# A change to a kernel

A Trainium2 kernel in raw Bass. Each change is traced through the code before it is run; then its result is given, and at the end why.

## The inputs

The reference program's inputs, by name, type and shape:

~~~text
L0_attn_inputs: float32 [4, 1024, 256]
L0_attn_attn_mask: bool [256, 256]
L0_attn_Wq: float32 [256, 256]
L0_attn_bq: float32 [256]
L0_attn_Wk: float32 [256, 256]
L0_attn_bk: float32 [256]
L0_attn_Wv: float32 [256, 256]
L0_attn_bv: float32 [256]
L0_attn_Wo: float32 [256, 256]
L0_attn_bo: float32 [256]
L0_attn_ln1_g: float32 [256]
L0_attn_ln1_b: float32 [256]
L0_attn_W1: float32 [256, 1024]
L0_attn_b1: float32 [1024]
L0_attn_W2: float32 [1024, 256]
L0_attn_b2: float32 [256]
L0_attn_ln2_g: float32 [256]
L0_attn_ln2_b: float32 [256]
L0_ffn_router_w: float32 [8, 256]
L0_ffn_expert_fc: float32 [8, 256, 1024]
L0_ffn_expert_proj: float32 [8, 256, 1024]
~~~

## The kernel

This version passes the check below. Parts that the changes do not touch are left out, as marked.

~~~python
from contextlib import ExitStack
import concourse.bass as bass
from concourse import mybir
ALU = mybir.AluOpType
ACT = mybir.ActivationFunctionType
F32 = mybir.dt.float32
I32 = mybir.dt.int32
AX_X, AX_XY = mybir.AxisListType.X, mybir.AxisListType.XY
P = 128
B, L, D = 4, 1024, 256
TOK = B * L
H, DH = 16, 16
F = 1024
E, HD = 8, 1024
EPS_FLOW, EPS_LN = 1e-6, 1e-5
KT = D // P
T = 512
NC = T // P
G = TOK // T
GPB = L // T
NT = TOK // P
FT = F // P
HPT = P // DH
ROW = D + 4
SLOTS = NT + E - 1
FE = HD // P
UNDER_FFN = 3
NO_TOKEN = 1 << 20
class Event:
    def __init__(self, sem, per):
        self.sem, self.per = sem, per
    def wait(self, eng, g, k):
        value = g * self.per + k
        if not isinstance(value, int) or value > 0:
            eng.wait_ge(self.sem, value)
EVENTS = {
# ... lines 37 to 41 left out
    "hg": NC, "h1": NC, "h1b": NC,
    "h1t": 2, "h1tc": 2, "w1": FT, "gelu": FT, "w2": FT, "r2": NC, "bs2": NC, "ba2": NC, "ve2": NC, "rs2": NC,
    "n2": NC, "lg2": NC, "l2": NC, "r3": NC, "bs3": NC, "ba3": NC, "ve3": NC, "rs3": NC, "xn": NC, "xr": NC,
    "xrt": NC, "xrtc": NC, "lgm": NC, "lg": NC,
}
SCHEDULE = [
    ("a_proj", 0), ("b_turn", 0), ("b_ffn", 0), ("a_dots1", 0), ("b_ffn", 1), ("a_share1", 0), ("b_ffn", 2),
    ("b_ffn", 3), ("a_dots2", 0), ("b_ffn", 4), ("a_comp", 0), ("a_share2", 0), ("b_ffn", 5), ("a_pairs", 0),
    ("b_ffn", 6), ("a_mix", 0), ("b_ffn", 7), ("a_pairs", 1), ("b_ffn", 8), ("b_tail", 0), ("a_mix", 1),
    ("b_tail", 1), ("a_pairs", 2), ("b_route", 0), ("b_tail", 2), ("a_mix", 2), ("b_logit", 0), ("b_route", 1),
    ("b_tail", 3), ("a_pairs", 3), ("b_logit", 1), ("b_route", 2), ("b_tail", 4), ("a_mix", 3), ("b_logit", 2),
    ("b_route", 3), ("b_logit", 3),
]
def all_groups(eng, steps):
    def beside(ga, half, gb):
        for name, i in SCHEDULE:
            if name in steps:
                if name[0] == "a" and ga is not None:
                    steps[name](ga, half, i)
                if name[0] == "b" and gb is not None:
                    steps[name](gb, 1 - half, i)
    beside(0, 0, None)
    beside(1, 1, 0)
    with eng.Fori(1, G // 2) as i:
        beside(i * 2, 0, i * 2 - 1)
        beside(i * 2 + 1, 1, i * 2)
    beside(None, 0, G - 1)
def build(nc, x_d, xT_d, wqkvo_d, bq_d, bk_d, bv_d, bo_d, g1_d, be1_d, w1_d, b1_d, w2_d, b2_d, g2_d, be2_d,
          rw_d, fc_d, pj_d, out_d):
    ctx = ExitStack()
    with ctx:
        def sb(name, shape, dt=F32, stack=ctx):
            return stack.enter_context(nc.sbuf_tensor(name, shape, dt))
        def sem(name):
            return ctx.enter_context(nc.semaphore(name))
        ident = sb("ident", [P, P])
        upto = sb("upto", [P, P])
        before = sb("before", [P, P])
        ones = sb("ones", [P, P])
        xr = sb("xr", [P, NT, ROW])
        logits = sb("logits", [P, NT, E])
        minus_half = sb("minus_half", [P, 1])
        early, early_i = sb("early", [P, E]), sb("early_i", [P, E], I32)
        tile_at, tile_at_i = sb("tile_at", [P, SLOTS]), sb("tile_at_i", [P, SLOTS], I32)
        part1 = ExitStack()
        def s1(name, shape, dt=F32):
            return sb(name, shape, dt, part1)
        w1 = s1("w1s", [P, KT, F])
        w2 = s1("w2s", [P, FT, D])
        rw = s1("rw", [P, KT, E])
# ... lines 92 to 95 left out
        h1b = s1("h1b", [P, 2, NC, D])
        h1T = s1("h1T", [P, KT, T])
        hT = s1("hT", [P, 2, T])
        r2, n2, lg2, l2, r3, xn = (s1(n, [P, 2, D]) for n in ("r2", "n2", "lg2", "l2", "r3", "xn"))
# ... lines 100 to 102 left out
        xrT = s1("xrT", [P, KT, P])
        empty = s1("empty", [P, ROW])
# ... lines 105 to 116 left out
        xT = s1("xT", [P, 2, KT, T])
# ... lines 118 to 140 left out
        def s2(name, shape, dt=F32):
            return sb(name, shape, dt, part2)
        xs = s2("xs", [P, 3, ROW])
# ... lines 144 to 147 left out
        res, y = s2("res", [P, 3, D]), s2("y", [P, 3, D])
        mst, mmv = s2("mst", [P, 3, 6]), s2("mmv", [P, 3, 2])
        mvare, mrstd = s2("mvare", [P, 3, 1]), s2("mrstd", [P, 3, 1])
        best, first = s2("best", [P, NT]), s2("first", [P, NT])
        hit, key, onehot = (s2(n, [P, NT, E]) for n in ("hit", "key", "onehot"))
        total, upto_tile = s2("total", [P, NT, E]), s2("upto_tile", [P, NT, E])
        count_i, filled = s2("count_i", [P, E], I32), s2("filled", [P, E])
        end, begin_at = s2("end", [P, E]), s2("begin_at", [P, E])
        place = s2("place", [P, NT, E])
        place_own, slot_f = s2("place_own", [P, NT, E]), s2("slot_f", [P, NT])
        slot = s2("slot", [P, NT], I32)
        passed, expert_f = s2("passed", [P, SLOTS, E]), s2("expert_f", [P, SLOTS])
        expert = s2("expert", [P, SLOTS], I32)
        fc = s2("fc", [P, 3, KT, HD])
        pj = s2("pj", [P, E, FE, D])
        part2.close()
        bank = [ctx.enter_context(nc.psum_tensor(f"bank{n}", [P, 512], F32)) for n in range(8)]
        pa, ps0, ps1, pm, pc, pb, po0, po1 = bank
        SUMS, CARRY = 0, 128
        BANK4 = [pa, ps0, ps1, pm]
        PAIR4 = [ps0, ps1, pa, pc]
        xs_d = nc.dram_tensor("routed_rows", [SLOTS * P, ROW], F32, kind="Internal").ap()
        ev = {name: Event(sem(name), per) for name, per in EVENTS.items()}
        S = {name: ev[name].sem for name in ev}
        weights_in, tables_in = sem("weights_in"), sem("tables_in")
        xT_in, x_in = [sem("xT_in0"), sem("xT_in1")], [sem("x_in0"), sem("x_in1")]
# ... lines 174 to 176 left out
        cleared = sem("cleared")
        experts_in = [sem(f"expert{e}_in") for e in range(E)]
        fc_in = [sem(f"fc_in{n}") for n in range(3)]
        scattered, gone = sem("scattered"), sem("gone")
        rt = sem("routing_step")
        sums_up = sem("sums_up")
        xs_in = [sem(f"xs_in{n}") for n in range(3)]
        y_out = [sem(f"y_out{n}") for n in range(3)]
        M = {name: Event(sem("m_" + name), per) for name, per in {
# ... lines 186 to 188 left out
        def apart(eng):
            eng.sem_inc(apart_sem, 1)
        def chunk(c):
            return slice(c * P, (c + 1) * P)
        def row(g, c):
            if isinstance(g, int):
                return xr[:, g * NC + c, 0:D]
            return xr[:, bass.ds(g * NC + c, 1), 0:D].rearrange("p a d -> p (a d)")
        def values(c, n):
            return vpad[:, c:c + n].rearrange("p c j (e k) -> p c (j e) k", e=2)[:, :, :, 0:DH]
        def diag(c):
            return vpad[:, c].rearrange("p j (e k) -> p j e k", e=2)[:, :, :, 0:DH]
        @block.sync
        def _(sp):
# ... lines 203 to 205 left out
            def load_xT(g, half):
                if not isinstance(g, int):
                    ev["proj"].wait(sp, g - 2, 6)
                sp.dma_start(xT[:, half], xT_d[:, :, g * T:g * T + T] if isinstance(g, int) else
                             xT_d[:, :, bass.ds(g * T, T)]).then_inc(xT_in[half], 16)
            def load_x(g, half):
                if not isinstance(g, int):
                    ev["r3"].wait(sp, g - 2, NC)
                src = x_d[:, g * NC:g * NC + NC] if isinstance(g, int) else x_d[:, bass.ds(g * NC, NC)]
                sp.dma_start(x[:, half], src).then_inc(x_in[half], 16)
# ... lines 216 to 223 left out
            sp.dma_start(rw[:], rw_d.rearrange("(k p) n -> p k n", p=P)).then_inc(tables_in, 16)
            load_xT(1, 1)
            load_x(1, 1)
            sp.wait_ge(cleared, 1)
            for a in range(3):
                n = SLOTS // 3
                sp.dma_start(xs_d.rearrange("(s p) r -> p s r", p=P)[:, a * n:a * n + n, :],
                             empty[:].unsqueeze(1).broadcast_to([P, n, ROW])).then_inc(gone, 16)
            with sp.Fori(1, G // 2) as i:
                for half in range(2):
                    load_xT(i * 2 + half, half)
                    load_x(i * 2 + half, half)
            def load_expert(e):
                sp.dma_start(pj[:, e], pj_d[e].rearrange("(k p) n -> p k n", p=P)).then_inc(experts_in[e], 16)
            ev["h1"].wait(sp, G - 1, NC)
            for e in range(UNDER_FFN, E):
                load_expert(e)
            for name in ("h1b", "l2", "xr", "lg"):
                ev[name].wait(sp, G - 1, NC)
            for e in range(UNDER_FFN):
                load_expert(e)
# ... lines 245 to 253 left out
            def load_rows(t, s):
                j = t * 3 + s
                if not isinstance(t, int):
                    M["res"].wait(sp, j - 3, 1)
                    apart(sp)
                src = xs_d[j * P:j * P + P, :] if isinstance(j, int) else xs_d[bass.ds(j * P, P), :]
                sp.dma_start(xs[:, s], src).then_inc(xs_in[s], 16)
            sp.wait_ge(rt, R_DONE)
            for s in range(3):
                load_up(0, s)
            sp.wait_ge(scattered, 16 * NT)
            for s in range(3):
                load_rows(0, s)
            with sp.Fori(1, SLOTS // 3) as t:
# ... lines 268 to 273 left out
        def _(pe):
            pe.wait_ge(weights_in, 16 * 4)
            pe.wait_ge(masks_done, 1)
            pe.wait_ge(vector_ready, TABLES)
            wq, wk, wv, wo = (wqkvo[:, n] for n in range(4))
            def project(g, half, _):
                pe.wait_ge(xT_in[half], (g - half) * 8 + 16)
                for n, w in enumerate((wq, wq, wk, wk)):
                    m = n % 2
                    if n == 0:
                        ev["r1"].wait(pe, g - 1, NC)
                    if n == 1:
                        ev["sttmp"].wait(pe, g - 1, NC)
                    if n == 2:
                        ev["sm"].wait(pe, g - 1, 4 * NC)
                    if n == 3:
                        ev["xatc"].wait(pe, g - 1, NC)
                    for k in range(KT):
                        last = nc.tensor.matmul(BANK4[n][:], w[:, k, chunk(m)], xT[:, half, k, :],
                                                start=(k == 0), stop=(k == KT - 1))
                    last.then_inc(S["proj"], 1)
                for n in range(2):
                    ev["sig"].wait(pe, g, n + 1)
                    for c in range(2):
                        for k in range(KT):
                            last = nc.tensor.matmul(BANK4[n][:, c * D:c * D + D], xT[:, half, k, chunk(2 * n + c)],
                                                    wv[:, k, :], start=(k == 0), stop=(k == KT - 1))
                    last.then_inc(S["proj"], 1)
            def dots(g, ready, done):
                ev[ready].wait(pe, g, 2)
                for c in range(NC):
# ... lines 305 to 314 left out
            def dots1(g, half, _):
                dots(g, "dot1", "hs1")
# ... lines 317 to 399 left out
            def ffn(g, half, f):
# ... lines 401 to 409 left out
                if f > 0:
                    ev["gelu"].wait(pe, g, f)
                    if f == 1:
                        ev["r2"].wait(pe, g - 1, NC)
                        ev["lg"].wait(pe, g - 1, NC)
                    for c in range(NC):
                        last = nc.tensor.matmul((po0, po1)[c // 2][:, (c % 2) * D:(c % 2) * D + D],
                                                hT[:, (f - 1) % 2, chunk(c)], w2[:, f - 1, :],
# ... lines 418 to 428 left out
            def logit(g, half, c):
                ev["xrtc"].wait(pe, g, c + 1)
                ev["r2"].wait(pe, g, 2)
                ev["lg"].wait(pe, g, c)
                for m in range(KT):
                    last = nc.tensor.matmul(po0[:, 0:E], xrT[:, m, :],
                                            rw[:, m, :], start=(m == 0), stop=(m == KT - 1))
                last.then_inc(S["lgm"], 1)
            pe.wait_ge(tables_in, 16 * 10)
            all_groups(pe, {"a_proj": project, "a_dots1": dots1, "a_share1": share1, "a_dots2": dots2,
                            "a_comp": comp_carry, "a_share2": share2, "a_pairs": pairs, "a_mix": mix,
                            "b_turn": turn, "b_ffn": ffn, "b_route": route, "b_logit": logit})
            pe.wait_ge(rt, R_ONEHOT)
            flat = onehot[:].rearrange("p t e -> p (t e)")
            nc.tensor.matmul(pa[:, 0:NT * E], before[:], flat, start=True, stop=True)
            nc.tensor.matmul(ps0[:, 0:NT * E], ones[:], flat, start=True, stop=True).then_inc(sums_up, 1)
            h_bank, x_bank, o_bank = (ps0, ps1), pa, pb
            def turn_rows(t, s):
                j = t * 3 + s
                pe.wait_ge(xs_in[s], t * 16 + 16)
                M["xsT"].wait(pe, j - 1, 1)
                for m in range(KT):
                    last = nc.tensor.transpose(x_bank[:, chunk(m)], xs[:, s, chunk(m)], ident[:])
                last.then_inc(M["turned"].sem, 1)
# ... lines 453 to 471 left out
                    last = nc.tensor.matmul(o_bank[:, 0:D], actT[:, s, f, :], pj[:, bass.ds(own, 1), f, :].rearrange("p a n -> p (a n)"),
                                            start=(f == 0), stop=(f == FE - 1))
                last.then_inc(M["down"].sem, 1)
            pe.wait_ge(rt, R_DONE)
            for e in range(E):
                pe.wait_ge(experts_in[e], 16)
            turn_rows(0, 0)
# ... lines 479 to 496 left out
        def _(act):
            act.wait_ge(weights_in, 16 * 4)
            act.wait_ge(tables_in, 16 * 10)
            def squash(g, half, _):
                for n in range(4):
                    ev["proj"].wait(act, g, n + 1)
                    dst, bias, m = (qT, bq, n) if n < 2 else (kT, bk, n - 2)
                    nc.scalar.activation(dst[:, m, :], BANK4[n][:], ACT.Sigmoid, bias=bias[:, m:m + 1])\
                        .then_inc(S["sig"], 1)
# ... lines 506 to 540 left out
                    .then_inc(S["gelu"], 1)
            def take_row(g, half, c):
                ev["xn"].wait(act, g, c + 1)
                nc.scalar.activation(row(g, c), xn[:, c % 2], ACT.Copy).then_inc(S["xr"], 1)
                ev["xrt"].wait(act, g, c + 1)
                ev["lgm"].wait(act, g, c)
                nc.scalar.activation(xrT[:].rearrange("p a b -> p (a b)"), pb[:, 0:D], ACT.Copy)\
                    .then_inc(S["xrtc"], 1)
            all_groups(act, {"a_proj": squash, "a_dots2": exps,
                             "a_share2": split_q, "a_pairs": take_k, "a_mix": take_x, "b_turn": take_h, "b_ffn": gelu,
                             "b_route": take_row})
# ... lines 552 to 569 left out
        def _(pool):
            made = [0]
            def make(ins):
                made[0] += 1
                ins.then_inc(masks, 1)
                pool.wait_ge(masks, made[0])
# ... lines 576 to 613 left out
            make(nc.gpsimd.memset(total_ex[:], 0.0))
            make(nc.gpsimd.iota(early_i[:], [[1, E]], base=-E, channel_multiplier=0))
            make(nc.gpsimd.tensor_copy(early[:], early_i[:]))
            make(nc.gpsimd.iota(tile_at_i[:], [[P, SLOTS]], base=0, channel_multiplier=0))
            make(nc.gpsimd.tensor_copy(tile_at[:], tile_at_i[:]))
            make(nc.gpsimd.memset(vpad[:], 0.0))
            pool.sem_inc(masks_done, 1)
            make(nc.gpsimd.iota(xr[:].bitcast(I32)[:, :, D:ROW], [[P, NT], [0, ROW - D]], base=0,
                                channel_multiplier=1))
            make(nc.gpsimd.memset(empty[:, 0:D], 0.0))
            make(nc.gpsimd.memset(empty[:].bitcast(I32)[:, D:ROW], NO_TOKEN))
            pool.sem_inc(cleared, 1)
            pool.wait_ge(tables_in, 16 * 10)
            def add_bo(g, half, _):
                pool.wait_ge(x_in[half], (g - half) * 8 + 16)
                ev["r1"].wait(pool, g - 1, NC)
                nc.gpsimd.tensor_tensor(xb[:], x[:, half], bo[:].unsqueeze(1).broadcast_to([P, NC, D]), ALU.add)\
                    .then_inc(S["xb"], 1)
# ... lines 632 to 643 left out
                nc.gpsimd.tensor_tensor(h1b[:, half, c], h1[:, half, c], b2[:], ALU.add).then_inc(S["h1b"], 1)
# ... lines 645 to 656 left out
                nc.gpsimd.tensor_tensor(l2[:, c % 2], lg2[:, c % 2], be2[:], ALU.add).then_inc(S["l2"], 1)
# ... lines 658 to 661 left out
                    apart(pool)
                    nc.gpsimd.tensor_scalar(qm[:, 1, m], cc[:, 0, m], parity[:, 1:2], None, ALU.mult)\
                        .then_inc(S["qm1"], 1)
            all_groups(pool, {"a_proj": add_bo, "a_share2": split_q, "a_mix": norm1, "b_tail": norm2})
            pool.wait_ge(rt, R_DONE)
            pool.wait_ge(gone, 16 * 3)
            for t in range(NT):
                nc.gpsimd.indirect_dma_start(
                    out=xs_d, out_offset=bass.IndirectOffsetOnAxis(ap=slot[:, t:t + 1], axis=0),
                    in_=xr[:, t, :], in_offset=None).then_inc(scattered, 16)
            def store(t, s):
                M["vare"].wait(pool, t * 3 + s, 1)
                nc.gpsimd.tensor_tensor(mrstd[:, s], mvare[:, s], minus_half[:], ALU.pow).then_inc(M["rstd"].sem, 1)
                M["y"].wait(pool, t * 3 + s, 1)
# ... lines 676 to 683 left out
        def _(dve):
            dve.wait_ge(masks_done, 1)
            made = [0]
            def make(ins):
                made[0] += 1
                ins.then_inc(vector_ready, 1)
                dve.wait_ge(vector_ready, made[0])
# ... lines 691 to 712 left out
            def dot(w, other, done):
                flat = cc[:, w].rearrange("p m t -> p (m t)")
                nc.vector.scalar_tensor_tensor(flat, other[:].rearrange("p m t -> p (m t)"), EPS_FLOW, flat,
                                               ALU.add, ALU.mult).then_inc(S[done], 1)
            def begin(g, half, _):
                ev["sig"].wait(dve, g, 4)
                ev["upd"].wait(dve, g - 1, NC)
                for w in range(2):
                    for m in range(KT):
                        scan(cc[:, w, m], (kT, qT)[w][:, m], EPS_FLOW if half == 0 else
                             carry1[:, 2 * w + m:2 * w + m + 1], "scan1")
                ev["scan1"].wait(dve, g, 4)
                nc.vector.tensor_copy(carry1[:].unsqueeze(2), cc[:, :, :, T - 1:T].rearrange("p w m t -> p (w m) t"))\
                    .then_inc(S["carry1"], 1)
                ev["carry1"].wait(dve, g, 1)
                dot(0, qT, "dot1")
                dot(1, kT, "dot1")
                for n in range(2):
                    ev["proj"].wait(dve, g, 5 + n)
                    nc.vector.tensor_tensor(values(2 * n, 2), BANK4[n][:].rearrange("p (c h d) -> p c h d", c=2, d=DH),
                                            bv[:].rearrange("p (h d) -> p h d", d=DH).unsqueeze(1).broadcast_to(
                                                [P, 2, H, DH]), ALU.add).then_inc(S["v"], 1)
# ... lines 735 to 821 left out
            def tail(g, half, c):
# ... lines 823 to 830 left out
                if c > 0:
# ... lines 832 to 836 left out
                    ev["xr"].wait(dve, g, d - 1)
                    ev["xrt"].wait(dve, g, d - 1)
                    norm(g, d + 1, 2, r3[:, d % 2], xn[:, d % 2], d, "xn")
            def take_logits(g, half, c):
                ev["lgm"].wait(dve, g, c + 1)
                at = logits[:, g * NC + c, :] if isinstance(g, int) else logits[:, bass.ds(g * NC + c, 1), :]\
                    .rearrange("p a e -> p (a e)")
                nc.vector.tensor_copy(at, po0[:, 0:E])\
                    .then_inc(S["lg"], 1)
            all_groups(dve, {"a_proj": begin, "a_dots1": share1, "a_share1": scaled, "a_dots2": conserve,
                             "a_comp": scale_q, "a_share2": scaled_q, "a_pairs": pairs, "a_mix": mix,
                             "b_tail": tail, "b_logit": take_logits})
            steps = [0]
            def step(ins):
                steps[0] += 1
                ins.then_inc(rt, 1)
                dve.wait_ge(rt, steps[0])
            def over_e(tile):
                return tile[:].unsqueeze(2).broadcast_to([P, NT, E])
            def over_t(tile):
                return tile[:].unsqueeze(1).broadcast_to([P, NT, E])
            ev["lg"].wait(dve, G - 1, NC)
            ev["lgm"].wait(dve, G - 1, NC)
            step(nc.vector.tensor_reduce(best[:], logits[:], AX_X, ALU.max))
            step(nc.vector.tensor_tensor(hit[:], logits[:], over_e(best), ALU.is_equal))
            step(nc.vector.tensor_tensor(key[:], hit[:], over_t(early), ALU.mult))
            step(nc.vector.tensor_reduce(first[:], key[:], AX_X, ALU.min))
            step(nc.vector.tensor_tensor(onehot[:], over_t(early), over_e(first), ALU.is_equal))
            assert steps[0] == R_ONEHOT
            dve.wait_ge(sums_up, 1)
            step(nc.vector.tensor_copy(total[:].rearrange("p t e -> p (t e)"), ps0[:, 0:NT * E]))
            for e in range(E):
                step(nc.vector.tensor_tensor_scan(upto_tile[:, :, e], ones[:, 0:NT], total[:, :, e], 0.0,
                                                  ALU.mult, ALU.add))
            step(nc.vector.tensor_scalar(count_i[:], upto_tile[:, NT - 1, :], float(P - 1), None, ALU.add))
            step(nc.vector.tensor_scalar(count_i[:], count_i[:], 7, 7, ALU.arith_shift_right,
                                         ALU.logical_shift_left))
            step(nc.vector.tensor_copy(filled[:], count_i[:]))
            step(nc.vector.tensor_tensor_scan(end[:], ones[:, 0:E], filled[:], 0.0, ALU.mult, ALU.add))
            step(nc.vector.tensor_tensor(begin_at[:], end[:], filled[:], ALU.subtract))
            step(nc.vector.tensor_tensor(place[:], upto_tile[:], total[:], ALU.subtract))
            step(nc.vector.tensor_tensor(place[:], place[:], over_t(begin_at), ALU.add))
            step(nc.vector.tensor_tensor(place[:], pa[:, 0:NT * E].rearrange("p (t e) -> p t e", e=E), place[:],
                                         ALU.add))
            step(nc.vector.tensor_tensor(place_own[:], place[:], onehot[:], ALU.mult))
            step(nc.vector.tensor_reduce(slot_f[:], place_own[:], AX_X, ALU.add))
            step(nc.vector.tensor_copy(slot[:], slot_f[:]))
            step(nc.vector.tensor_tensor(passed[:], tile_at[:].unsqueeze(2).broadcast_to([P, SLOTS, E]),
                                         end[:].unsqueeze(1).broadcast_to([P, SLOTS, E]), ALU.is_ge))
            step(nc.vector.tensor_reduce(expert_f[:], passed[:], AX_X, ALU.add))
            step(nc.vector.tensor_scalar(expert[:], expert_f[:], float(E - 1), None, ALU.min))
            assert steps[0] == R_DONE
            def square(t, s):
                j = t * 3 + s
                for n, src in enumerate((ps0, ps1)):
                    M["relu"].wait(dve, j, n + 1)
                    M["down"].wait(dve, j - 3, 1)
                    nc.vector.tensor_tensor(actT[:, s, 4 * n:4 * n + 4, :].rearrange("p f t -> p (f t)"), src[:],
                                            relu[:, n], ALU.mult).then_inc(M["act"].sem, 1)
            def finish(t, s):
                j = t * 3 + s
                M["down"].wait(dve, j, 1)
                dve.wait_ge(xs_in[s], t * 16 + 16)
                if not isinstance(t, int) or t > 0:
                    dve.wait_ge(y_out[s], t * 16)
                    apart(dve)
                nc.vector.tensor_copy(token[:, s:s + 1], xs[:, s, D:D + 1].bitcast(I32)).then_inc(M["token"].sem, 1)
                nc.vector.tensor_tensor(res[:, s], pb[:, 0:D], xs[:, s, 0:D], ALU.add).then_inc(M["res"].sem, 1)
                M["res"].wait(dve, j, 1)
                nc.vector.bn_stats(mst[:, s], res[:, s]).then_inc(M["stats"].sem, 1)
                M["stats"].wait(dve, j, 1)
                apart(dve)
                nc.vector.bn_aggr(mmv[:, s], mst[:, s]).then_inc(M["aggr"].sem, 1)
                M["aggr"].wait(dve, j, 1)
                nc.vector.tensor_scalar(mvare[:, s], mmv[:, s, 1:2], EPS_LN, None, ALU.add)\
                    .then_inc(M["vare"].sem, 1)
                M["rstd"].wait(dve, j, 1)
                nc.vector.tensor_scalar(y[:, s], res[:, s], mmv[:, s, 0:1], mrstd[:, s], ALU.subtract, ALU.mult)\
                    .then_inc(M["y"].sem, 1)
# ... lines 916 to 924 left out
                    finish(t, s)
            finish(SLOTS // 3 - 1, 2)
TABLES = 3 + 4 + 1 + 2 * 5
R_ONEHOT = 5
R_DONE = R_ONEHOT + 1 + E + 11 + 3
_INS = ["x", "xT", "wqkvo", "bq", "bk", "bv", "bo", "g1", "be1", "w1", "b1", "w2", "b2", "g2", "be2", "rw", "fc", "pj"]
def kernel(**inputs):
    import numpy as np
# ... lines 933 to 936 left out
    def columns(vector):
        return vector.reshape(-1, P).T
# ... lines 939 to 952 left out
    args = [nc.dram_tensor(n, arrays[n].shape, mybir.dt.from_np(arrays[n].dtype), kind="ExternalInput").ap()
            for n in arrays]
    out = nc.dram_tensor("out_rows", [TOK, D], F32, kind="ExternalOutput").ap()
# ... lines 956 to 959 left out
~~~

## The check

Each version is built for the chip and then run in the instruction-level simulator with its race detector on. The run must end, and the outputs must be finite and agree with the reference within bounds. A version can fail by a data race, a semaphore race, a deadlock, NaN or inf, wrong values, a read of memory that it has not written, or a refusal by the build. The simulator fills memory that was never written with NaN and refuses most reads of bytes that still belong to an earlier tile.

## Change 1, to the kernel above

~~~diff
--- before.py
+++ after.py
@@ -26,6 +26,7 @@
 FE = HD // P
 UNDER_FFN = 3
 NO_TOKEN = 1 << 20
+BEFORE_ANY = 2 * NC * 16
 class Event:
     def __init__(self, sem, per):
         self.sem, self.per = sem, per
@@ -42,30 +43,32 @@
     "hg": NC, "h1": NC, "h1b": NC,
     "h1t": 2, "h1tc": 2, "w1": FT, "gelu": FT, "w2": FT, "r2": NC, "bs2": NC, "ba2": NC, "ve2": NC, "rs2": NC,
     "n2": NC, "lg2": NC, "l2": NC, "r3": NC, "bs3": NC, "ba3": NC, "ve3": NC, "rs3": NC, "xn": NC, "xr": NC,
-    "xrt": NC, "xrtc": NC, "lgm": NC, "lg": NC,
+    "xrt": NC, "xrtc": NC, "lgm": NC, "choose": 5, "count": 1, "place": 3, "acc": 1, "slot": 1, "scattered": 16 * NC,
 }
 SCHEDULE = [
-    ("a_proj", 0), ("b_turn", 0), ("b_ffn", 0), ("a_dots1", 0), ("b_ffn", 1), ("a_share1", 0), ("b_ffn", 2),
+    ("a_proj", 0), ("c_count", 0), ("a_proj", 1), ("a_proj", 2), ("a_proj", 3), ("a_proj", 4), ("a_proj", 5),
+    ("b_turn", 0), ("b_ffn", 0), ("a_dots1", 0), ("b_ffn", 1), ("a_share1", 0), ("b_ffn", 2),
     ("b_ffn", 3), ("a_dots2", 0), ("b_ffn", 4), ("a_comp", 0), ("a_share2", 0), ("b_ffn", 5), ("a_pairs", 0),
     ("b_ffn", 6), ("a_mix", 0), ("b_ffn", 7), ("a_pairs", 1), ("b_ffn", 8), ("b_tail", 0), ("a_mix", 1),
     ("b_tail", 1), ("a_pairs", 2), ("b_route", 0), ("b_tail", 2), ("a_mix", 2), ("b_logit", 0), ("b_route", 1),
     ("b_tail", 3), ("a_pairs", 3), ("b_logit", 1), ("b_route", 2), ("b_tail", 4), ("a_mix", 3), ("b_logit", 2),
-    ("b_route", 3), ("b_logit", 3),
+    ("b_route", 3), ("b_logit", 3), ("b_choose", 0),
 ]
+LAG = {"a": 0, "b": 1, "c": 2}
 def all_groups(eng, steps):
-    def beside(ga, half, gb):
+    def period(n, half):
         for name, i in SCHEDULE:
             if name in steps:
-                if name[0] == "a" and ga is not None:
-                    steps[name](ga, half, i)
-                if name[0] == "b" and gb is not None:
-                    steps[name](gb, 1 - half, i)
-    beside(0, 0, None)
-    beside(1, 1, 0)
+                g = n - LAG[name[0]]
+                if not isinstance(n, int) or 0 <= g < G:
+                    steps[name](g, half ^ (LAG[name[0]] & 1), i)
+    period(0, 0)
+    period(1, 1)
     with eng.Fori(1, G // 2) as i:
-        beside(i * 2, 0, i * 2 - 1)
-        beside(i * 2 + 1, 1, i * 2)
-    beside(None, 0, G - 1)
+        period(i * 2, 0)
+        period(i * 2 + 1, 1)
+    period(G, 0)
+    period(G + 1, 1)
 def build(nc, x_d, xT_d, wqkvo_d, bq_d, bk_d, bv_d, bo_d, g1_d, be1_d, w1_d, b1_d, w2_d, b2_d, g2_d, be2_d,
           rw_d, fc_d, pj_d, out_d):
     ctx = ExitStack()
@@ -78,8 +81,13 @@
         upto = sb("upto", [P, P])
         before = sb("before", [P, P])
         ones = sb("ones", [P, P])
-        xr = sb("xr", [P, NT, ROW])
-        logits = sb("logits", [P, NT, E])
+        xrow = sb("xrow", [P, 2, NC, ROW])
+        best, first = sb("best", [P, NC]), sb("first", [P, NC])
+        hit, key, onehot = (sb(n, [P, NC, E]) for n in ("hit", "key", "onehot"))
+        place, place_own, slot_f = sb("place", [P, NC, E]), sb("place_own", [P, NC, E]), sb("slot_f", [P, NC])
+        slot = sb("slot", [P, 2, NC], I32)
+        acc, begin_at = sb("acc", [P, E]), sb("begin_at", [P, E])
+        begin_i = sb("begin_i", [P, E], I32)
         minus_half = sb("minus_half", [P, 1])
         early, early_i = sb("early", [P, E]), sb("early_i", [P, E], I32)
         tile_at, tile_at_i = sb("tile_at", [P, SLOTS]), sb("tile_at_i", [P, SLOTS], I32)
@@ -148,25 +156,21 @@
         res, y = s2("res", [P, 3, D]), s2("y", [P, 3, D])
         mst, mmv = s2("mst", [P, 3, 6]), s2("mmv", [P, 3, 2])
         mvare, mrstd = s2("mvare", [P, 3, 1]), s2("mrstd", [P, 3, 1])
-        best, first = s2("best", [P, NT]), s2("first", [P, NT])
-        hit, key, onehot = (s2(n, [P, NT, E]) for n in ("hit", "key", "onehot"))
-        total, upto_tile = s2("total", [P, NT, E]), s2("upto_tile", [P, NT, E])
         count_i, filled = s2("count_i", [P, E], I32), s2("filled", [P, E])
-        end, begin_at = s2("end", [P, E]), s2("begin_at", [P, E])
-        place = s2("place", [P, NT, E])
-        place_own, slot_f = s2("place_own", [P, NT, E]), s2("slot_f", [P, NT])
-        slot = s2("slot", [P, NT], I32)
+        end, unused = s2("end", [P, E]), s2("unused", [P, E])
         passed, expert_f = s2("passed", [P, SLOTS, E]), s2("expert_f", [P, SLOTS])
-        expert = s2("expert", [P, SLOTS], I32)
+        skipped, over = s2("skipped", [P, SLOTS, E]), s2("over", [P, SLOTS])
+        expert, at_tile = s2("expert", [P, SLOTS], I32), s2("at_tile", [P, SLOTS], I32)
         fc = s2("fc", [P, 3, KT, HD])
         pj = s2("pj", [P, E, FE, D])
         part2.close()
         bank = [ctx.enter_context(nc.psum_tensor(f"bank{n}", [P, 512], F32)) for n in range(8)]
         pa, ps0, ps1, pm, pc, pb, po0, po1 = bank
         SUMS, CARRY = 0, 128
+        EARLIER, TOTAL = NC * E, 2 * NC * E
         BANK4 = [pa, ps0, ps1, pm]
         PAIR4 = [ps0, ps1, pa, pc]
-        xs_d = nc.dram_tensor("routed_rows", [SLOTS * P, ROW], F32, kind="Internal").ap()
+        xs_d = nc.dram_tensor("routed_rows", [(E * NT + 1) * P, ROW], F32, kind="Internal").ap()
         ev = {name: Event(sem(name), per) for name, per in EVENTS.items()}
         S = {name: ev[name].sem for name in ev}
         weights_in, tables_in = sem("weights_in"), sem("tables_in")
@@ -177,9 +181,9 @@
         cleared = sem("cleared")
         experts_in = [sem(f"expert{e}_in") for e in range(E)]
         fc_in = [sem(f"fc_in{n}") for n in range(3)]
-        scattered, gone = sem("scattered"), sem("gone")
+        ids_next = sem("ids_next")
+        gone = sem("gone")
         rt = sem("routing_step")
-        sums_up = sem("sums_up")
         xs_in = [sem(f"xs_in{n}") for n in range(3)]
         y_out = [sem(f"y_out{n}") for n in range(3)]
         M = {name: Event(sem("m_" + name), per) for name, per in {
@@ -190,10 +194,8 @@
             eng.sem_inc(apart_sem, 1)
         def chunk(c):
             return slice(c * P, (c + 1) * P)
-        def row(g, c):
-            if isinstance(g, int):
-                return xr[:, g * NC + c, 0:D]
-            return xr[:, bass.ds(g * NC + c, 1), 0:D].rearrange("p a d -> p (a d)")
+        def wait_scattered(eng, g):
+            eng.wait_ge(S["scattered"], BEFORE_ANY + (g - 1) * NC * 16)
         def values(c, n):
             return vpad[:, c:c + n].rearrange("p c j (e k) -> p c (j e) k", e=2)[:, :, :, 0:DH]
         def diag(c):
@@ -224,21 +226,28 @@
             sp.dma_start(rw[:], rw_d.rearrange("(k p) n -> p k n", p=P)).then_inc(tables_in, 16)
             load_xT(1, 1)
             load_x(1, 1)
+            tiles_d = xs_d.rearrange("(s p) r -> p s r", p=P)
+            def empty_tiles(g):
+                for e in range(E):
+                    at = e * NT + g * NC
+                    dst = tiles_d[:, at:at + NC, :] if isinstance(g, int) else tiles_d[:, bass.ds(at, NC), :]
+                    sp.dma_start(dst, empty[:].unsqueeze(1).broadcast_to([P, NC, ROW])).then_inc(gone, 16)
             sp.wait_ge(cleared, 1)
-            for a in range(3):
-                n = SLOTS // 3
-                sp.dma_start(xs_d.rearrange("(s p) r -> p s r", p=P)[:, a * n:a * n + n, :],
-                             empty[:].unsqueeze(1).broadcast_to([P, n, ROW])).then_inc(gone, 16)
+            sp.dma_start(tiles_d[:, E * NT:E * NT + 1, :], empty[:].unsqueeze(1).broadcast_to([P, 1, ROW]))\
+                .then_inc(gone, 16)
+            for g in range(2):
+                empty_tiles(g)
             with sp.Fori(1, G // 2) as i:
                 for half in range(2):
                     load_xT(i * 2 + half, half)
                     load_x(i * 2 + half, half)
+                    empty_tiles(i * 2 + half)
             def load_expert(e):
                 sp.dma_start(pj[:, e], pj_d[e].rearrange("(k p) n -> p k n", p=P)).then_inc(experts_in[e], 16)
             ev["h1"].wait(sp, G - 1, NC)
             for e in range(UNDER_FFN, E):
                 load_expert(e)
-            for name in ("h1b", "l2", "xr", "lg"):
+            for name in ("h1b", "l2", "xr", "lgm"):
                 ev[name].wait(sp, G - 1, NC)
             for e in range(UNDER_FFN):
                 load_expert(e)
@@ -256,12 +265,14 @@
                 if not isinstance(t, int):
                     M["res"].wait(sp, j - 3, 1)
                     apart(sp)
-                src = xs_d[j * P:j * P + P, :] if isinstance(j, int) else xs_d[bass.ds(j * P, P), :]
-                sp.dma_start(xs[:, s], src).then_inc(xs_in[s], 16)
-            sp.wait_ge(rt, R_DONE)
+                at = at_tile[0:1, j:j + 1] if isinstance(j, int) else at_tile[0:1, bass.ds(j, 1)]
+                n = sp.value_load(at, min_val=0, max_val=E * NT)
+                sp.dma_start(xs[:, s], tiles_d[:, bass.ds(n, 1), :].rearrange("p a r -> p (a r)")).then_inc(xs_in[s], 16)
+            sp.wait_ge(rt, R_EXPERT)
             for s in range(3):
                 load_up(0, s)
-            sp.wait_ge(scattered, 16 * NT)
+            sp.wait_ge(rt, R_DONE)
+            sp.wait_ge(S["scattered"], BEFORE_ANY + 16 * NT)
             for s in range(3):
                 load_rows(0, s)
             with sp.Fori(1, SLOTS // 3) as t:
@@ -276,10 +287,11 @@
             pe.wait_ge(masks_done, 1)
             pe.wait_ge(vector_ready, TABLES)
             wq, wk, wv, wo = (wqkvo[:, n] for n in range(4))
-            def project(g, half, _):
-                pe.wait_ge(xT_in[half], (g - half) * 8 + 16)
-                for n, w in enumerate((wq, wq, wk, wk)):
-                    m = n % 2
+            def project(g, half, n):
+                if n == 0:
+                    pe.wait_ge(xT_in[half], (g - half) * 8 + 16)
+                if n < 4:
+                    w, m = (wq, wq, wk, wk)[n], n % 2
                     if n == 0:
                         ev["r1"].wait(pe, g - 1, NC)
                     if n == 1:
@@ -291,14 +303,14 @@
                     for k in range(KT):
                         last = nc.tensor.matmul(BANK4[n][:], w[:, k, chunk(m)], xT[:, half, k, :],
                                                 start=(k == 0), stop=(k == KT - 1))
-                    last.then_inc(S["proj"], 1)
-                for n in range(2):
-                    ev["sig"].wait(pe, g, n + 1)
+                else:
+                    ev["sig"].wait(pe, g, n - 3)
                     for c in range(2):
                         for k in range(KT):
-                            last = nc.tensor.matmul(BANK4[n][:, c * D:c * D + D], xT[:, half, k, chunk(2 * n + c)],
+                            last = nc.tensor.matmul(BANK4[n - 4][:, c * D:c * D + D],
+                                                    xT[:, half, k, chunk(2 * (n - 4) + c)],
                                                     wv[:, k, :], start=(k == 0), stop=(k == KT - 1))
-                    last.then_inc(S["proj"], 1)
+                last.then_inc(S["proj"], 1)
             def dots(g, ready, done):
                 ev[ready].wait(pe, g, 2)
                 for c in range(NC):
@@ -411,7 +423,7 @@
                     ev["gelu"].wait(pe, g, f)
                     if f == 1:
                         ev["r2"].wait(pe, g - 1, NC)
-                        ev["lg"].wait(pe, g - 1, NC)
+                        ev["acc"].wait(pe, g - 1, 1)
                     for c in range(NC):
                         last = nc.tensor.matmul((po0, po1)[c // 2][:, (c % 2) * D:(c % 2) * D + D],
                                                 hT[:, (f - 1) % 2, chunk(c)], w2[:, f - 1, :],
@@ -429,19 +441,26 @@
             def logit(g, half, c):
                 ev["xrtc"].wait(pe, g, c + 1)
                 ev["r2"].wait(pe, g, 2)
-                ev["lg"].wait(pe, g, c)
-                for m in range(KT):
-                    last = nc.tensor.matmul(po0[:, 0:E], xrT[:, m, :],
-                                            rw[:, m, :], start=(m == 0), stop=(m == KT - 1))
+                for m in range(KT):
+                    last = nc.tensor.matmul(po0[:, c * E:c * E + E], xrT[:, m, :],
+                                            rw[:, m, :], start=(m == 0), stop=(m == KT - 1), skip_group_check=True)
                 last.then_inc(S["lgm"], 1)
+            def count(g, half, _):
+                ev["choose"].wait(pe, g, 5)
+                own = onehot[:].rearrange("p c e -> p (c e)")
+                nc.tensor.matmul(po0[:, EARLIER:EARLIER + NC * E], before[:], own, start=True, stop=False,
+                                 skip_group_check=True)
+                for d in range(1, NC):
+                    nc.tensor.matmul(po0[:, EARLIER + d * E:EARLIER + NC * E], ones[:], own[:, 0:(NC - d) * E],
+                                     start=False, stop=(d == NC - 1), skip_group_check=True)
+                for c in range(NC):
+                    last = nc.tensor.matmul(po0[:, TOTAL:TOTAL + E], ones[:], own[:, c * E:c * E + E],
+                                            start=(c == 0), stop=(c == NC - 1), skip_group_check=True)
+                last.then_inc(S["count"], 1)
             pe.wait_ge(tables_in, 16 * 10)
             all_groups(pe, {"a_proj": project, "a_dots1": dots1, "a_share1": share1, "a_dots2": dots2,
                             "a_comp": comp_carry, "a_share2": share2, "a_pairs": pairs, "a_mix": mix,
-                            "b_turn": turn, "b_ffn": ffn, "b_route": route, "b_logit": logit})
-            pe.wait_ge(rt, R_ONEHOT)
-            flat = onehot[:].rearrange("p t e -> p (t e)")
-            nc.tensor.matmul(pa[:, 0:NT * E], before[:], flat, start=True, stop=True)
-            nc.tensor.matmul(ps0[:, 0:NT * E], ones[:], flat, start=True, stop=True).then_inc(sums_up, 1)
+                            "b_turn": turn, "b_ffn": ffn, "b_route": route, "b_logit": logit, "c_count": count})
             h_bank, x_bank, o_bank = (ps0, ps1), pa, pb
             def turn_rows(t, s):
                 j = t * 3 + s
@@ -472,7 +491,7 @@
                     last = nc.tensor.matmul(o_bank[:, 0:D], actT[:, s, f, :], pj[:, bass.ds(own, 1), f, :].rearrange("p a n -> p (a n)"),
                                             start=(f == 0), stop=(f == FE - 1))
                 last.then_inc(M["down"].sem, 1)
-            pe.wait_ge(rt, R_DONE)
+            pe.wait_ge(rt, R_EXPERT)
             for e in range(E):
                 pe.wait_ge(experts_in[e], 16)
             turn_rows(0, 0)
@@ -497,8 +516,8 @@
         def _(act):
             act.wait_ge(weights_in, 16 * 4)
             act.wait_ge(tables_in, 16 * 10)
-            def squash(g, half, _):
-                for n in range(4):
+            def squash(g, half, n):
+                if n < 4:
                     ev["proj"].wait(act, g, n + 1)
                     dst, bias, m = (qT, bq, n) if n < 2 else (kT, bk, n - 2)
                     nc.scalar.activation(dst[:, m, :], BANK4[n][:], ACT.Sigmoid, bias=bias[:, m:m + 1])\
@@ -541,7 +560,9 @@
                     .then_inc(S["gelu"], 1)
             def take_row(g, half, c):
                 ev["xn"].wait(act, g, c + 1)
-                nc.scalar.activation(row(g, c), xn[:, c % 2], ACT.Copy).then_inc(S["xr"], 1)
+                if c == 0:
+                    wait_scattered(act, g)
+                nc.scalar.activation(xrow[:, half, c, 0:D], xn[:, c % 2], ACT.Copy).then_inc(S["xr"], 1)
                 ev["xrt"].wait(act, g, c + 1)
                 ev["lgm"].wait(act, g, c)
                 nc.scalar.activation(xrT[:].rearrange("p a b -> p (a b)"), pb[:, 0:D], ACT.Copy)\
@@ -614,17 +635,23 @@
             make(nc.gpsimd.memset(total_ex[:], 0.0))
             make(nc.gpsimd.iota(early_i[:], [[1, E]], base=-E, channel_multiplier=0))
             make(nc.gpsimd.tensor_copy(early[:], early_i[:]))
-            make(nc.gpsimd.iota(tile_at_i[:], [[P, SLOTS]], base=0, channel_multiplier=0))
+            make(nc.gpsimd.iota(begin_i[:], [[NT * P, E]], base=0, channel_multiplier=0))
+            make(nc.gpsimd.tensor_copy(begin_at[:], begin_i[:]))
+            make(nc.gpsimd.tensor_copy(acc[:], begin_i[:]))
+            make(nc.gpsimd.iota(tile_at_i[:], [[1, SLOTS]], base=0, channel_multiplier=0))
             make(nc.gpsimd.tensor_copy(tile_at[:], tile_at_i[:]))
             make(nc.gpsimd.memset(vpad[:], 0.0))
             pool.sem_inc(masks_done, 1)
-            make(nc.gpsimd.iota(xr[:].bitcast(I32)[:, :, D:ROW], [[P, NT], [0, ROW - D]], base=0,
-                                channel_multiplier=1))
+            ids = xrow[:].rearrange("p a c r -> p (a c) r").bitcast(I32)[:, :, D:ROW]
+            make(nc.gpsimd.iota(ids, [[P, 2 * NC], [0, ROW - D]], base=-L, channel_multiplier=1))
             make(nc.gpsimd.memset(empty[:, 0:D], 0.0))
             make(nc.gpsimd.memset(empty[:].bitcast(I32)[:, D:ROW], NO_TOKEN))
             pool.sem_inc(cleared, 1)
+            pool.sem_inc(S["scattered"], BEFORE_ANY)
             pool.wait_ge(tables_in, 16 * 10)
-            def add_bo(g, half, _):
+            def add_bo(g, half, n):
+                if n > 0:
+                    return
                 pool.wait_ge(x_in[half], (g - half) * 8 + 16)
                 ev["r1"].wait(pool, g - 1, NC)
                 nc.gpsimd.tensor_tensor(xb[:], x[:, half], bo[:].unsqueeze(1).broadcast_to([P, NC, D]), ALU.add)\
@@ -662,13 +689,22 @@
                     apart(pool)
                     nc.gpsimd.tensor_scalar(qm[:, 1, m], cc[:, 0, m], parity[:, 1:2], None, ALU.mult)\
                         .then_inc(S["qm1"], 1)
-            all_groups(pool, {"a_proj": add_bo, "a_share2": split_q, "a_mix": norm1, "b_tail": norm2})
-            pool.wait_ge(rt, R_DONE)
-            pool.wait_ge(gone, 16 * 3)
-            for t in range(NT):
-                nc.gpsimd.indirect_dma_start(
-                    out=xs_d, out_offset=bass.IndirectOffsetOnAxis(ap=slot[:, t:t + 1], axis=0),
-                    in_=xr[:, t, :], in_offset=None).then_inc(scattered, 16)
+            def scatter(g, half, _):
+                wait_scattered(pool, g)
+                apart(pool)
+                mine = xrow[:, half].bitcast(I32)[:, :, D:D + 1]
+                nc.gpsimd.tensor_scalar(mine, mine, L, None, ALU.add).then_inc(ids_next, 1)
+                pool.wait_ge(ids_next, g + 1)
+                ev["xr"].wait(pool, g, NC)
+                pool.wait_ge(gone, (g + 1) * E * 16 + 16)
+                ev["slot"].wait(pool, g, 1)
+                apart(pool)
+                for c in range(NC):
+                    nc.gpsimd.indirect_dma_start(
+                        out=xs_d, out_offset=bass.IndirectOffsetOnAxis(ap=slot[:, half, c:c + 1], axis=0),
+                        in_=xrow[:, half, c, :], in_offset=None).then_inc(S["scattered"], 16)
+            all_groups(pool, {"a_proj": add_bo, "a_share2": split_q, "a_mix": norm1, "b_tail": norm2,
+                              "c_count": scatter})
             def store(t, s):
                 M["vare"].wait(pool, t * 3 + s, 1)
                 nc.gpsimd.tensor_tensor(mrstd[:, s], mvare[:, s], minus_half[:], ALU.pow).then_inc(M["rstd"].sem, 1)
@@ -714,7 +750,9 @@
                 flat = cc[:, w].rearrange("p m t -> p (m t)")
                 nc.vector.scalar_tensor_tensor(flat, other[:].rearrange("p m t -> p (m t)"), EPS_FLOW, flat,
                                                ALU.add, ALU.mult).then_inc(S[done], 1)
-            def begin(g, half, _):
+            def begin(g, half, n):
+                if n < 5:
+                    return
                 ev["sig"].wait(dve, g, 4)
                 ev["upd"].wait(dve, g - 1, NC)
                 for w in range(2):
@@ -837,54 +875,60 @@
                     ev["xr"].wait(dve, g, d - 1)
                     ev["xrt"].wait(dve, g, d - 1)
                     norm(g, d + 1, 2, r3[:, d % 2], xn[:, d % 2], d, "xn")
-            def take_logits(g, half, c):
-                ev["lgm"].wait(dve, g, c + 1)
-                at = logits[:, g * NC + c, :] if isinstance(g, int) else logits[:, bass.ds(g * NC + c, 1), :]\
-                    .rearrange("p a e -> p (a e)")
-                nc.vector.tensor_copy(at, po0[:, 0:E])\
-                    .then_inc(S["lg"], 1)
+            def over_e(tile, n):
+                return tile[:].unsqueeze(2).broadcast_to([P, n, E])
+            def over_t(tile, n):
+                return tile[:].unsqueeze(1).broadcast_to([P, n, E])
+            def choose(g, half, _):
+                lg = po0[:, 0:NC * E].rearrange("p (c e) -> p c e", e=E)
+                ev["lgm"].wait(dve, g, NC)
+                nc.vector.tensor_reduce(best[:], lg, AX_X, ALU.max).then_inc(S["choose"], 1)
+                ev["choose"].wait(dve, g, 1)
+                nc.vector.tensor_tensor(hit[:], lg, over_e(best, NC), ALU.is_equal).then_inc(S["choose"], 1)
+                ev["choose"].wait(dve, g, 2)
+                nc.vector.tensor_tensor(key[:], hit[:], over_t(early, NC), ALU.mult).then_inc(S["choose"], 1)
+                ev["choose"].wait(dve, g, 3)
+                nc.vector.tensor_reduce(first[:], key[:], AX_X, ALU.min).then_inc(S["choose"], 1)
+                ev["choose"].wait(dve, g, 4)
+                nc.vector.tensor_tensor(onehot[:], over_t(early, NC), over_e(first, NC), ALU.is_equal)\
+                    .then_inc(S["choose"], 1)
+            def place_rows(g, half, _):
+                ev["count"].wait(dve, g, 1)
+                ev["acc"].wait(dve, g - 1, 1)
+                nc.vector.tensor_tensor(place[:], po0[:, EARLIER:EARLIER + NC * E].rearrange("p (c e) -> p c e", e=E),
+                                        over_t(acc, NC), ALU.add).then_inc(S["place"], 1)
+                ev["place"].wait(dve, g, 1)
+                nc.vector.tensor_tensor(place_own[:], place[:], onehot[:], ALU.mult).then_inc(S["place"], 1)
+                nc.vector.tensor_tensor(acc[:], po0[:, TOTAL:TOTAL + E], acc[:], ALU.add).then_inc(S["acc"], 1)
+                ev["place"].wait(dve, g, 2)
+                nc.vector.tensor_reduce(slot_f[:], place_own[:], AX_X, ALU.add).then_inc(S["place"], 1)
+                ev["place"].wait(dve, g, 3)
+                wait_scattered(dve, g)
+                nc.vector.tensor_copy(slot[:, half], slot_f[:]).then_inc(S["slot"], 1)
             all_groups(dve, {"a_proj": begin, "a_dots1": share1, "a_share1": scaled, "a_dots2": conserve,
                              "a_comp": scale_q, "a_share2": scaled_q, "a_pairs": pairs, "a_mix": mix,
-                             "b_tail": tail, "b_logit": take_logits})
+                             "b_tail": tail, "b_choose": choose, "c_count": place_rows})
             steps = [0]
             def step(ins):
                 steps[0] += 1
                 ins.then_inc(rt, 1)
                 dve.wait_ge(rt, steps[0])
-            def over_e(tile):
-                return tile[:].unsqueeze(2).broadcast_to([P, NT, E])
-            def over_t(tile):
-                return tile[:].unsqueeze(1).broadcast_to([P, NT, E])
-            ev["lg"].wait(dve, G - 1, NC)
-            ev["lgm"].wait(dve, G - 1, NC)
-            step(nc.vector.tensor_reduce(best[:], logits[:], AX_X, ALU.max))
-            step(nc.vector.tensor_tensor(hit[:], logits[:], over_e(best), ALU.is_equal))
-            step(nc.vector.tensor_tensor(key[:], hit[:], over_t(early), ALU.mult))
-            step(nc.vector.tensor_reduce(first[:], key[:], AX_X, ALU.min))
-            step(nc.vector.tensor_tensor(onehot[:], over_t(early), over_e(first), ALU.is_equal))
-            assert steps[0] == R_ONEHOT
-            dve.wait_ge(sums_up, 1)
-            step(nc.vector.tensor_copy(total[:].rearrange("p t e -> p (t e)"), ps0[:, 0:NT * E]))
-            for e in range(E):
-                step(nc.vector.tensor_tensor_scan(upto_tile[:, :, e], ones[:, 0:NT], total[:, :, e], 0.0,
-                                                  ALU.mult, ALU.add))
-            step(nc.vector.tensor_scalar(count_i[:], upto_tile[:, NT - 1, :], float(P - 1), None, ALU.add))
-            step(nc.vector.tensor_scalar(count_i[:], count_i[:], 7, 7, ALU.arith_shift_right,
-                                         ALU.logical_shift_left))
+            ev["acc"].wait(dve, G - 1, 1)
+            step(nc.vector.tensor_tensor(filled[:], acc[:], begin_at[:], ALU.subtract))
+            step(nc.vector.tensor_scalar(count_i[:], filled[:], float(P - 1), None, ALU.add))
+            step(nc.vector.tensor_scalar(count_i[:], count_i[:], 7, None, ALU.arith_shift_right))
             step(nc.vector.tensor_copy(filled[:], count_i[:]))
             step(nc.vector.tensor_tensor_scan(end[:], ones[:, 0:E], filled[:], 0.0, ALU.mult, ALU.add))
-            step(nc.vector.tensor_tensor(begin_at[:], end[:], filled[:], ALU.subtract))
-            step(nc.vector.tensor_tensor(place[:], upto_tile[:], total[:], ALU.subtract))
-            step(nc.vector.tensor_tensor(place[:], place[:], over_t(begin_at), ALU.add))
-            step(nc.vector.tensor_tensor(place[:], pa[:, 0:NT * E].rearrange("p (t e) -> p t e", e=E), place[:],
-                                         ALU.add))
-            step(nc.vector.tensor_tensor(place_own[:], place[:], onehot[:], ALU.mult))
-            step(nc.vector.tensor_reduce(slot_f[:], place_own[:], AX_X, ALU.add))
-            step(nc.vector.tensor_copy(slot[:], slot_f[:]))
             step(nc.vector.tensor_tensor(passed[:], tile_at[:].unsqueeze(2).broadcast_to([P, SLOTS, E]),
-                                         end[:].unsqueeze(1).broadcast_to([P, SLOTS, E]), ALU.is_ge))
+                                         over_t(end, SLOTS), ALU.is_ge))
             step(nc.vector.tensor_reduce(expert_f[:], passed[:], AX_X, ALU.add))
             step(nc.vector.tensor_scalar(expert[:], expert_f[:], float(E - 1), None, ALU.min))
+            assert steps[0] == R_EXPERT
+            step(nc.vector.tensor_scalar(unused[:], filled[:], -1.0, float(NT), ALU.mult, ALU.add))
+            step(nc.vector.tensor_tensor(skipped[:], passed[:], over_t(unused, SLOTS), ALU.mult))
+            step(nc.vector.tensor_reduce(over[:], skipped[:], AX_X, ALU.add))
+            step(nc.vector.tensor_tensor(over[:], over[:], tile_at[:], ALU.add))
+            step(nc.vector.tensor_scalar(at_tile[:], over[:], float(E * NT), None, ALU.min))
             assert steps[0] == R_DONE
             def square(t, s):
                 j = t * 3 + s
@@ -925,8 +969,8 @@
                     finish(t, s)
             finish(SLOTS // 3 - 1, 2)
 TABLES = 3 + 4 + 1 + 2 * 5
-R_ONEHOT = 5
-R_DONE = R_ONEHOT + 1 + E + 11 + 3
+R_EXPERT = 8
+R_DONE = R_EXPERT + 5
 _INS = ["x", "xT", "wqkvo", "bq", "bk", "bv", "bo", "g1", "be1", "w1", "b1", "w2", "b2", "g2", "be2", "rw", "fc", "pj"]
 def kernel(**inputs):
     import numpy as np
~~~

### Trace

1. Diff in order.
- BEFORE_ANY = 2*4*16 = 128. EVENTS drops "lg" and adds choose, count, place, acc, slot and scattered.
- SCHEDULE splits `a_proj` into six steps and adds `c_count` and `b_choose`. LAG gives c a lag of 2.
- SBUF: `xr` and `logits` give way to `xrow[P,2,NC,ROW]`. Routing tiles move to ctx, and part2 loses some tiles and gains skipped, over, at_tile and unused.
- `routed_rows` has 257 tiles. `sums_up` goes and `ids_next` is new.
- SP: `empty_tiles(g)` issues 8 DMAs per group on `gone`, and `load_rows` uses `value_load`.
- PE: project is split, logits use four column groups of po0, and count writes po0 columns 32..71.
- ACT: `take_row` writes xrow after `wait_scattered`.
- Pool: `scatter` runs per group. DVE: choose, place_rows and a new final step chain.

2. Periods. G = 8. n=0 runs a0. n=1 runs a1 and b0. The Fori runs n=2..7, so a2..a7, b1..b6, c0..c5. n=8 runs b7 and c6, and n=9 runs c7. Each group appears once. Halves: b flips and c keeps, so c0 has half 0 and c7 half 1. These match parity.

3. Could the split projection deadlock? PE at period n runs project 0, then `count(n-2)`, which waits for choose 5. DVE issued that at the end of period n-1. DVE then runs `place_rows(n-2)` on count and `begin` at step 5. ACT's squash waits on proj n+1, and PE's steps 4 and 5 wait on sig 1 and 2 from earlier squashes. Pool's `scatter(n-2)` waits for slot, from DVE. In these printed lines no cycle appears.

4. po0 use. `logit` waits `r2` to 2, so chunks 0 and 1 have been consumed, then writes columns 0..31. DVE reads only after `ev["lgm"].wait(dve, g, NC)`. Count waits for choose 5, after both readers of lg. FFN f=1 of group g waits `acc` of g-1, which DVE signals on its last po0 read; the earlier place read was waited for by `ev["place"].wait(dve, g, 1)`. No bank collision follows.

5. has_written. Count's first matmul has start=True on 32..63, clearing the bank's bits and setting those columns. d=1 adds to 40..63, d=2 to 48..63, d=3 to 56..63, each onto set bits. TOTAL's start=True clears the bank's bits after EARLIER is complete, and data stay. Four logit groups are sequential, so clearing bits loses nothing.

6. Arithmetic. acc starts at e*4096, so place = base + earlier rank. Group g can use at most tiles (g+1)*4 of an expert, matching `empty_tiles(0..g)`. IDs start at -1024 + 128*slot + p. Adding 1024 gives 0..511 for g=0, 512..1023 for g=1, and 1024.. for g=2. At the end, over = j + sum of (32 - filled) over passed experts. For an unused j this is at least 256 and is clamped to tile 256, which holds `empty`. `value_load` bounds 0..256 fit.

7. Register waits at g=0 in the loop: acc gives 0, and scattered gives 128 - 64 = 64, already met by `pool.sem_inc(S["scattered"], BEFORE_ANY)`. These are non-negative.

8. Removed `lg` waits. xrT reuse is held by `ev["lgm"].wait(act, g, c)`. SP's loads of the first `UNDER_FFN` experts now wait on `lgm`, and routing tiles live in ctx, so late routing is not under part2. `empty` is in part1, and SP does not visibly wait on `gone` before loading experts. Lines 245 to 253 and the tile offsets are partly left out, so whether this overlap exists stays open.

9. `gone`, by hand. SP issues the spare tile plus 8 DMAs for g=0 and 8 for g=1: 17 DMAs, with no wait between them, full total 272. Pool's `scatter(0)` waits `(0+1)*8*16+16` = 144 and needs the first nine. Can others meet that count? Each DMA posts completions from up to 16 engines that finish independently. The Trainium skill's DMA page says that with two DMAs in flight on one semaphore, a later one's early completions can fill an earlier one's count. So group 1's fills can supply increments while a group 0 fill is incomplete on a slow engine. Does something else hold `scatter(0)`? It runs in period 2, and its `xr` and `slot` waits do not count these DMAs. They make it late in time, and Pool's `add_bo(2)` before it waits for 32 on `x_in[0]`, which takes in a load that SP issued after the fills of groups 0 and 1.

10. A middle trip. `scatter(2)` waits 3*128+16 = 400. Group 3's fills follow group 2's on SP after load waits on `proj` and `r3` only. Again nothing waits for group 2's fills before group 3's are issued. If the wait is met early, the fill may land over a scattered row, which is a DRAM conflict as a consequence.

11. `scattered`. `scatter(g)` begins with `wait_scattered(pool, g)`: value 128 + (g-1)*64, meaning groups 0..g-2 are complete. For g=1 this is 128, already true at the start, so its four DMAs are issued while group 0's may be in flight. `take_row(2)` waits 192 in period 3, meant as group 0's 64 increments. `scatter(1)` is also in period 3, earlier in the schedule, and posts to the same semaphore. For example, 60 increments of group 0 and 4 of group 1 also make 64. ACT would then rewrite `xrow[:, 0]` while group 0's DMA reads it.

12. Does another wait close step 11? `slot` for g=1 comes from DVE, whose `wait_scattered(dve, 1)` is also 128. `ids_next` counts Pool arithmetic only. `xr` and `gone` say nothing of scatter completion. The same pattern holds at g=4: 128 + 3*64 = 320 is expected from groups 0..2, yet group 3 may contribute. Only the last wait, `BEFORE_ANY + 16 * NT` = 640, is a full total.

13. Contrast within the file: `xT_in`, `x_in` and `xs_in` use one semaphore per half or slot, with a reuse wait, so each threshold is the full total issued. `gone` and `scattered` lack that property. Same-queue issue does not restore it: the DMA page says that completion is not FIFO per issuing engine.

14. Weighing. Arithmetic, PSUM bits and the schedule close. The likely faults are intermediate thresholds on shared DMA semaphores, first at `gone` 144 and then at `scattered` 192. Memory conflicts would be their consequence. The forecast is a semaphore race; the residual chance is that the detector treats one queue's increments as ordered.

Verdict before the run: it fails with a semaphore race (chance of passing: 32 in 100).

### Result

The version produced NaN or inf.

~~~text
NonfiniteError: xrow has 384 nan elements, 1.153846153846154%
~~~

## Trying a fix

The message counts 384 NaN elements in `xrow`, 1.1538 percent, so the access holds 33280 elements: 128 partitions by `ROW` = 260, one `in_=xrow[:, half, c, :]` of `scatter`. 384 is 128 by 3, the columns `D+1` to `D+3`. The changed `iota` fills columns `D:ROW` from `base=-L`, giving -1024 to -1 over the eight slots. A small negative int32 has all exponent bits set, so read as `F32` it is NaN. Before group 0's first scatter, `mine` adds `L` to column `D:D+1` only; the other three stay negative. The change to `base=-L` with that one-column add set it off. One repair is to make every copied id column non-negative before the DMA. Widening `mine` to `D:ROW` keeps the four copies alike.

~~~diff
--- before.py
+++ after.py
@@ -693,5 +693,5 @@
                 wait_scattered(pool, g)
                 apart(pool)
-                mine = xrow[:, half].bitcast(I32)[:, :, D:D + 1]
+                mine = xrow[:, half].bitcast(I32)[:, :, D:ROW]
                 nc.gpsimd.tensor_scalar(mine, mine, L, None, ALU.add).then_inc(ids_next, 1)
                 pool.wait_ge(ids_next, g + 1)
~~~

The add now turns all four id columns into 0 to 511 for group 0 and 512 to 1023 for group 1, bit patterns that are finite in `F32`. It stays behind `wait_scattered` and before `ids_next`, and it touches no column that `take_row` writes. No space or count changes. The larger risk is hidden behind the NaN: the intermediate thresholds on `gone` and `scattered` from steps 9 to 11 remain and may be reported as a semaphore race. Chance of passing: 36 in 100.

The patched version stopped with an error in the simulator.

~~~text
RuntimeError: Attempt to update semaphore #177 scattered in software dma but it must start at 0 and instead its value is 128
~~~

### A second try, on top of the first

The NaN is gone; a fault it hid shows. `scatter` issues its scatters from Pool as software DMAs, and these want their semaphore at 0 on first use. `pool.sem_inc(S["scattered"], BEFORE_ANY)` had set it to 2 * 4 * 16 = 128, the value named. The preset served `wait_scattered`, negative without it at group 0. A repair needs non-negative waits with no preset. One semaphore per half gives `(g - half) * NC * 8`: 0 for groups 0 and 1, then 64 per earlier group of that half, always a full total. That also mends step 11. `gone` may have step 9's slip; if so, SP must wait for all earlier fills before a group's; it also waits for the last ones before expert loads, which likely reuse the bytes of `empty`.

~~~diff
--- before.py
+++ after.py
@@ -27,5 +27,4 @@
 UNDER_FFN = 3
 NO_TOKEN = 1 << 20
-BEFORE_ANY = 2 * NC * 16
 class Event:
     def __init__(self, sem, per):
@@ -44,5 +43,5 @@
     "h1t": 2, "h1tc": 2, "w1": FT, "gelu": FT, "w2": FT, "r2": NC, "bs2": NC, "ba2": NC, "ve2": NC, "rs2": NC,
     "n2": NC, "lg2": NC, "l2": NC, "r3": NC, "bs3": NC, "ba3": NC, "ve3": NC, "rs3": NC, "xn": NC, "xr": NC,
-    "xrt": NC, "xrtc": NC, "lgm": NC, "choose": 5, "count": 1, "place": 3, "acc": 1, "slot": 1, "scattered": 16 * NC,
+    "xrt": NC, "xrtc": NC, "lgm": NC, "choose": 5, "count": 1, "place": 3, "acc": 1, "slot": 1,
 }
 SCHEDULE = [
@@ -183,4 +182,5 @@
         fc_in = [sem(f"fc_in{n}") for n in range(3)]
         ids_next = sem("ids_next")
+        scattered = [sem("scattered0"), sem("scattered1")]
         gone = sem("gone")
         rt = sem("routing_step")
@@ -195,6 +195,7 @@
         def chunk(c):
             return slice(c * P, (c + 1) * P)
-        def wait_scattered(eng, g):
-            eng.wait_ge(S["scattered"], BEFORE_ANY + (g - 1) * NC * 16)
+        def wait_scattered(eng, g, half):
+            if not isinstance(g, int) or g > 1:
+                eng.wait_ge(scattered[half], (g - half) * NC * 8)
         def values(c, n):
             return vpad[:, c:c + n].rearrange("p c j (e k) -> p c (j e) k", e=2)[:, :, :, 0:DH]
@@ -229,4 +230,5 @@
             tiles_d = xs_d.rearrange("(s p) r -> p s r", p=P)
             def empty_tiles(g):
+                sp.wait_ge(gone, g * E * 16 + 16)
                 for e in range(E):
                     at = e * NT + g * NC
@@ -246,4 +248,5 @@
                 sp.dma_start(pj[:, e], pj_d[e].rearrange("(k p) n -> p k n", p=P)).then_inc(experts_in[e], 16)
             ev["h1"].wait(sp, G - 1, NC)
+            sp.wait_ge(gone, G * E * 16 + 16)
             for e in range(UNDER_FFN, E):
                 load_expert(e)
@@ -273,5 +276,6 @@
                 load_up(0, s)
             sp.wait_ge(rt, R_DONE)
-            sp.wait_ge(S["scattered"], BEFORE_ANY + 16 * NT)
+            for half in range(2):
+                sp.wait_ge(scattered[half], 8 * NT)
             for s in range(3):
                 load_rows(0, s)
@@ -562,5 +566,5 @@
                 ev["xn"].wait(act, g, c + 1)
                 if c == 0:
-                    wait_scattered(act, g)
+                    wait_scattered(act, g, half)
                 nc.scalar.activation(xrow[:, half, c, 0:D], xn[:, c % 2], ACT.Copy).then_inc(S["xr"], 1)
                 ev["xrt"].wait(act, g, c + 1)
@@ -648,5 +652,4 @@
             make(nc.gpsimd.memset(empty[:].bitcast(I32)[:, D:ROW], NO_TOKEN))
             pool.sem_inc(cleared, 1)
-            pool.sem_inc(S["scattered"], BEFORE_ANY)
             pool.wait_ge(tables_in, 16 * 10)
             def add_bo(g, half, n):
@@ -691,5 +694,5 @@
                         .then_inc(S["qm1"], 1)
             def scatter(g, half, _):
-                wait_scattered(pool, g)
+                wait_scattered(pool, g, half)
                 apart(pool)
                 mine = xrow[:, half].bitcast(I32)[:, :, D:ROW]
@@ -703,5 +706,5 @@
                     nc.gpsimd.indirect_dma_start(
                         out=xs_d, out_offset=bass.IndirectOffsetOnAxis(ap=slot[:, half, c:c + 1], axis=0),
-                        in_=xrow[:, half, c, :], in_offset=None).then_inc(S["scattered"], 16)
+                        in_=xrow[:, half, c, :], in_offset=None).then_inc(scattered[half], 16)
             all_groups(pool, {"a_proj": add_bo, "a_share2": split_q, "a_mix": norm1, "b_tail": norm2,
                               "c_count": scatter})
@@ -904,5 +907,5 @@
                 nc.vector.tensor_reduce(slot_f[:], place_own[:], AX_X, ALU.add).then_inc(S["place"], 1)
                 ev["place"].wait(dve, g, 3)
-                wait_scattered(dve, g)
+                wait_scattered(dve, g, half)
                 nc.vector.tensor_copy(slot[:, half], slot_f[:]).then_inc(S["slot"], 1)
             all_groups(dve, {"a_proj": begin, "a_dots1": share1, "a_share1": scaled, "a_dots2": conserve,
~~~

Both scatter semaphores start at 0, and each group's 64 increments come only after Pool has seen the full total of its half. SP's added waits look only at its own earlier fills, so no cycle arises, and later `gone` increments are ordered after those Pool counts. One more semaphore is taken. What remains open is whether the moved second-part tiles overlap first-part tiles still in use, since those offsets rest on left-out lines. Chance of passing: 62 in 100.

The patched version passed the check.

The pass confirms the two patches together. Both scatter semaphores start at 0, so the preset fault is cured (not run on a chip). The waits on `gone` were not tested alone, and the one before the expert loads guesses at left-out lines. "SP must wait for all earlier fills" is too strong: one semaphore per half would do too, if SP waited for that half's earlier fills before it issued more on it. The wait gives up overlap between the fills of different groups and holds back later loads.

## Why change 1 failed

The checker refuses NaN bits that this DMA reads through a float32 view, whatever the integers mean; that comes from the first message. Before the change `base=0` kept all four id columns finite. The printed uses of a fetched row read `xs[:, s, 0:D]`, the chunks inside `D`, and `D:D+1` as I32, and the DMA has no cast, so a chip would move unused padding (not run). Widening `mine` therefore only quiets that check.

The second fault is a rule of use. The Trainium skill's DMA page wants a semaphore dedicated to DMA, at 0 when a DMA first uses it. Before the change nothing but the scatters raised `scattered`, and its one wait was for the full `16 * NT`.

The trace in hindsight. Step 6 stopped short: its numbers hold for column `D`, but it did not ask what the other three id columns hold. Comparing `D:ROW` in the iota, `D:D+1` in `mine` and `in_=xrow[:, half, c, :]` in the DMA shows the three uncorrected columns before any run. Step 7 stopped short too: its values hold, but it checked only that the preset made the waits non-negative, not whether a DMA may start on a semaphore that is not at 0. Step 14 went wrong: it counted the arithmetic as closed and named the thresholds alone as the faults, while the runs stopped on the id columns and then on the preset.

The forecast rested on steps 9 to 12. Their counts hold: 144 of 272 on `gone`, and 60 + 4 = 64 on `scattered`. Both failing runs stopped on other faults and reported no race, so whether the detector would have objected later is not known. The patched version removes the ambiguity on `scattered`: `scattered[half]` reaches a full total before that half scatters again; and SP waits for `g * E * 16 + 16` on `gone` before it issues group g's fills.

To carry over. When a change makes integer values negative inside a float32 tile, compare the columns written, the columns later corrected and the columns a DMA reads, because small negative int32 values are NaN bit patterns to this checker. When it presets a semaphore, check that the semaphore is at 0 when a software DMA first uses it.
